# A change to a kernel

A Trainium2 kernel in raw Bass. Each change is traced through the code before it is run; then its result is given, and at the end why.

## The inputs

From the reference program:

~~~python
kernel_name = 'mk_prb_d1_jaxref_r4_2e98cc'
~~~

The reference program's inputs, by name, type and shape:

~~~text
L0_attn_x: float32 [4, 1024, 256]
L0_attn_Wq: float32 [256, 256]
L0_attn_bq: float32 [256]
L0_attn_Wk: float32 [256, 256]
L0_attn_bk: float32 [256]
L0_attn_Wv: float32 [256, 256]
L0_attn_bv: float32 [256]
L0_ffn_Wg: float32 [16, 256]
L0_ffn_We_gate: float32 [16, 128, 256]
L0_ffn_We_up: float32 [16, 128, 256]
L0_ffn_We_down: float32 [16, 256, 128]
L0_ffn_Ws_gate: float32 [512, 256]
L0_ffn_Ws_up: float32 [512, 256]
L0_ffn_Ws_down: float32 [256, 512]
L0_ffn_Wsg: float32 [1, 256]
~~~

## The kernel

This version passes the check below. Parts that the changes do not touch are left out, as marked.

~~~python
from contextlib import ExitStack
import numpy as np
import concourse.bass as bass
from concourse import mybir
F32 = mybir.dt.float32
F32R = mybir.dt.float32r
BF16 = mybir.dt.bfloat16
I32 = mybir.dt.int32
U32 = mybir.dt.uint32
ALU = mybir.AluOpType
ACT = mybir.ActivationFunctionType
X = mybir.AxisListType.X
P = 128
NB, NT, D = 4, 1024, 256
TILES = NB * NT // P
BT = NT // P
KD = D // P
NE, HID = 16, 128
SH = 512
SJ = SH // P
TOPK = 2
CT = 4
CHUNK = CT * P
NCH = TILES // CT
BLOCKS = TOPK * TILES + NE
PAIRS = BLOCKS // 2
RC = NE + 2
EPS = 1e-5
XR = 4
KEEP = 4
XF = 4
BANK = 512
HI, LO = 0, 1
PASSES = ((HI, HI), (HI, LO), (LO, HI))
def shape_constants():
# ... lines 36 to 38 left out
    before = [(e[:, None] == col[None, :] % NE) & (P // NE * c + j[:, None] < col[None, :] // NE)
              for c in range(TILES * NE // P)]
# ... lines 41 to 46 left out
    f = np.concatenate([
        np.eye(P, dtype=np.float32),
        np.tile(np.arange(NE, dtype=np.float32), (P, 1)),
        np.tile((np.arange(NE)[None, :] <= np.arange(NE)[:, None]).reshape(-1).astype(np.float32), (P, 1)),
        np.tile(np.arange(BLOCKS, dtype=np.float32), (P, 1)),
    ], axis=1)
    return f, bf
class Signal:
    def __init__(self, sem):
        self.sem, self.count = sem, 0
class Queue:
    def __init__(self):
        self.steps = []
    def __call__(self, waits, fn, signal=None, by=1):
        event = None
        if signal is not None:
            signal.count += by
            event = (signal, signal.count)
        self.steps.append(([w for w in waits if w is not None], fn, signal, by))
        return event
    def emit(self, engine):
        seen = {}
        for waits, fn, signal, by in self.steps:
            for s, value in waits:
                if seen.get(s, 0) < value:
                    engine.wait_ge(s.sem, value)
                    seen[s] = value
            ins = fn(engine)
            if signal is not None:
                ins.then_inc(signal.sem, by)
def lay_out(Wq, Wk, Wv, Wg, We_gate, We_up, We_down, Ws_gate, Ws_up, Ws_down, Wsg):
    def turned(w):
        return w.T.reshape(-1, P, w.shape[0]).transpose(1, 0, 2)
# ... lines 80 to 89 left out
def build(nc, x, bq, bk, bv, Wqkv, Wr, We, Ws, const_f, const_b, out):
    ctx = ExitStack()
    with ctx:
        top = [(nc.sbuf_base + 63) // 64 * 64]
        def region(nbytes):
            at = top[0]
            top[0] += (nbytes + 31) // 32 * 32
            assert top[0] <= nc.sbuf_usable_end, top[0]
            return at
        def at(name, off, shape, dt=F32):
            return nc.alloc_sbuf_tensor_at(name, shape, dt, offset=off)
        def own(name, shape, dt=F32):
            size = 4 if dt in (F32, F32R, I32, U32) else 2
            return at(name, region(size * int(np.prod(shape[1:]))), shape, dt)
        acc = own("acc", [P, TILES, D])
        EWC = 3 * D
# ... lines 106 to 111 left out
        ew = at("ew", r_ew, [P, NE, 2, EWC], F32R)
        sw = at("sw", r_w, [P, 2, 3 * KD * SH], F32R)
        hT = at("hT", r_h, [P, 2, SJ, CHUNK], F32R)
        stage_s = at("stage_s", r_h, [P, 3 * KD * SH])
        xT = at("xT", r_xt, [P, 2, 2, KD, CHUNK], F32R)
        xn = at("xn", r_xn, [P, CT, D])
        stage_e = at("stage_e", r_st, [P, 2, 3 * D])
        xTf = at("xTf", r_ew + 4 * 2 * EWC * 4, [P, XF, BANK])
        xn_r = at("xn_r", r_ew + 6 * 2 * EWC * 4, [P, XF, 2, D])
        xn_keep = at("xn_keep", r_ew + 8 * 2 * EWC * 4, [P, KEEP * CT, D])
        last_e = r_ew + (NE - 1) * 2 * EWC * 4
        cb_before = at("cb_before", last_e, [P, TILES * NE // P, TILES * NE], BF16)
# ... lines 124 to 159 left out
        CB = P + 2 + NE
# ... lines 161 to 167 left out
        quot = own("quot", [P, TILES])
        negm = own("negm", [P, TILES])
        std1 = own("std1", [P, TILES])
        rstd = own("rstd", [P, TILES])
        ek = own("ek", [P, TOPK, TILES])
        gap = own("gap", [P, TILES])
        score = own("score", [P, 3, TILES])
        slotf = own("slotf", [P, TOPK, TILES])
        slot = own("slot", [P, TOPK, TILES], U32)
        nblk_i = own("nblk_i", [P, 2, NE], I32)
        nblk = own("nblk", [P, 3, NE])
        tri_tmp = slot_tmp
        blk_f = own("blk_f", [P, BLOCKS])
        blk_e = own("blk_e", [P, BLOCKS], I32)
        bqk = own("bqk", [P, 2, KD])
        bqs = own("bqs", [P, KD])
        bvb = own("bvb", [P, D])
        nmax = own("nmax", [P, 2])
        lsum = own("lsum", [P, 2])
        rsum = own("rsum", [P, 2])
        stage_qkv = [at("stage_q", r_w + 20480, [P, KD * D]), at("stage_k", r_w + 22528, [P, KD * D]),
                     at("stage_v", r_xn + 2 * D * 4 * XR, [P, KD * D])]
        zero = own("zero", [P, D])
        ps = ctx.enter_context(nc.psum_tensor("ps", [P, 8, BANK], F32))
        xtab = nc.dram_tensor("xtab", (BLOCKS * P, D), F32, kind="Internal").ap()
        ytab = nc.dram_tensor("ytab", (BLOCKS * P, D), F32, kind="Internal").ap()
        def sig(name):
            return Signal(ctx.enter_context(nc.semaphore(name)))
        pe, act, dve, pool, sp = (Queue() for _ in range(5))
        x_t = x.rearrange("(i p) d -> p i d", p=P)
        out_t = out.rearrange("(i p) d -> p i d", p=P)
        s_id = sig("identity_loaded")
        s_cf, s_cb, s_ri = sig("const_f_loaded"), sig("const_b_loaded"), sig("router_loaded")
        s_x = [sig(f"x_loaded{c}") for c in range(NCH)]
        s_ss = [sig(f"shared_w_loaded{n}") for n in range(3)]
        s_bias = sig("bias_loaded")
        s_se = [sig(f"expert_w_loaded{n}") for n in range(2)]
        s_zero = sig("zero_made")
        s_zf = sig("table_zeroed")
        def load(q, dst, src, signal, waits=()):
            return q(waits, lambda e: e.dma_start(dst, src), signal, 16)
        def load_x(q, c):
            return load(q, acc[:, CT * c:CT * c + CT, :], x_t[:, CT * c:CT * c + CT, :], s_x[c])
        x_in = [load_x(sp, 0)]
        ident_in = load(act, ident, const_f[:, 0:P], s_id)
        router_ready = load(act, router[:, :, :], Wr, s_ri)
        x_in += [load_x(act, 1)]
        third = KD * SH
        shared_in = []
        for n in range(3):
            shared_in.append(load(sp, stage_s[:, n * third:(n + 1) * third], Ws[:, n * third:(n + 1) * third], s_ss[n]))
            x_in += [load_x(sp, 2 + n)]
        x_in += [load_x(sp, c) for c in range(5, NCH)]
        zero_made = pool([], lambda e: e.memset(zero[:, :], 0.0), s_zero)
        const_in = load(sp, cf[:, P:], const_f[:, P:], s_cf)
        load(sp, cb[:, :], const_b[:, 0:CB], s_cb)
        cb_in = load(sp, cb_before[:, :, :], const_b[:, CB:].rearrange("p (c n) -> p c n", n=TILES * NE), s_cb)
        for n, b in enumerate((bq, bk)):
            sp([], lambda e, n=n, b=b: e.dma_start(bqk[:, n, :], b.rearrange("(k p) -> p k", p=P),
                                                   allow_slow_non_contiguous=True), s_bias, 16)
        bias_in = load(sp, bvb[:, :], bass.AP(tensor=bv.tensor, offset=bv.offset, ap=[[0, P], [1, D]]), s_bias)
        def zero_table():
            rows = BLOCKS * P // 4
            for n in range(4):
                ev = load(sp, xtab[n * rows:(n + 1) * rows, :].rearrange("(p r) d -> p r d", p=P),
                          zero[:, :].unsqueeze(1).to_broadcast([P, rows // P, D]), s_zf, [zero_made])
            return ev
        a_hi, d_lo = sig("hi_written"), sig("lo_written")
        def split(src, hi, lo, waits, scale=None, bias=None, out_waits=()):
            if bias is not None:
                f = lambda e: e.activation(hi, src, ACT.Identity, bias=bias)
            elif scale is not None:
                f = lambda e: e.activation(hi, src, ACT.Copy, scale=scale)
            else:
                f = lambda e: e.activation(hi, src, ACT.Copy)
            hi_done = act([*waits, *out_waits], f, a_hi)
            hif = hi.bitcast(F32)
            if bias is not None:
                g = lambda e: e.scalar_tensor_tensor(out=lo, in0=src, scalar=bias, in1=hif,
                                                     op0=ALU.add, op1=ALU.subtract)
            elif scale is not None:
                g = lambda e: e.scalar_tensor_tensor(out=lo, in0=src, scalar=scale, in1=hif,
                                                     op0=ALU.mult, op1=ALU.subtract)
            else:
                g = lambda e: e.tensor_tensor(lo, src, hif, ALU.subtract)
            return dve([hi_done], g, d_lo)
        def product(dst, stationary, moving, waits, signal=None, steps=KD):
            n, total, ev = 0, steps * len(PASSES), None
            for k in range(steps):
                for a, b in PASSES:
                    last = n == total - 1
                    ev = pe(waits if n == 0 else [],
                            lambda e, a=a, b=b, k=k, n=n, last=last: e.matmul(
                                dst, stationary(a, k), moving(b, k), start=(n == 0), stop=last),
                            signal if last else None)
                    n += 1
            return ev
        def turn(dst, srcs, waits, signal):
            ev = None
            for n, s in enumerate(srcs):
                last = n == len(srcs) - 1
                ev = pe(waits if n == 0 else [],
                        lambda e, n=n, s=s: e.transpose(dst[:, n * P:(n + 1) * P], s, ident),
                        signal if last else None)
            return ev
# ... lines 273 to 275 left out
        def turn_bank():
            t_next[0] += 1
            return t_next[0] % 2
        def turn_and_split(srcs, hi, lo, waits, scale=None, out_waits=()):
            b = turn_bank()
            n = len(srcs) * P
            ready = turn(ps[:, b, :], srcs, [*waits, t_free[b]], p_t)
            t_free[b] = split(ps[:, b, 0:n], hi, lo, [ready], scale=scale, out_waits=out_waits)
            return t_free[b]
        act([zero_made], lambda e: e.activation(fetched[:, :], zero[:, 0:1], ACT.Sqrt))
        d_st, d_mv, d_var, a_std = sig("stats"), sig("mean_var"), sig("var_eps"), sig("std")
        d_rec, d_std1, d_std2, d_rstd = sig("rec_std"), sig("std_a"), sig("std_b"), sig("rstd")
        d_xn, a_xn, d_negm = sig("normed"), sig("normed_a"), sig("neg_mean")
        rstd_ev, stats_ev, std_ev, negm_ev = ([None] * NCH for _ in range(4))
        def stats(c):
            for i in range(CT * c, CT * c + CT):
                s = dve([x_in[c]], lambda e, i=i: e.bn_stats(st6[:, i, :], acc[:, i, :]), d_st)
            for i in range(CT * c, CT * c + CT):
                stats_ev[c] = dve([s], lambda e, i=i: e.bn_aggr(mv[:, i, :], st6[:, i, :]), d_mv)
        def root(*chunks):
            ts = slice(CT * chunks[0], CT * chunks[-1] + CT)
            m = stats_ev[chunks[-1]]
            v = dve([m], lambda e: e.tensor_scalar(var_q[:, ts], mv[:, ts, 1], EPS, 0.25, ALU.add, ALU.mult), d_var)
            std_ev[chunks[-1]] = act([v], lambda e: e.activation(std0[:, ts], var_q[:, ts], ACT.Sqrt), a_std)
        def inverse_std(*chunks):
            ts = slice(CT * chunks[0], CT * chunks[-1] + CT)
            r = dve([std_ev[chunks[-1]]], lambda e: e.reciprocal(quot[:, ts], std0[:, ts]), d_rec)
            r = dve([r], lambda e: e.tensor_tensor(quot[:, ts], quot[:, ts], var_q[:, ts], ALU.mult), d_std1)
            r = dve([r], lambda e: e.tensor_tensor(std1[:, ts], quot[:, ts], std0[:, ts], ALU.add), d_std2)
            r = dve([r], lambda e: e.reciprocal(rstd[:, ts], std1[:, ts]), d_rstd)
            n = dve([r], lambda e: e.scalar_tensor_tensor(
                out=negm[:, ts], in0=mv[:, ts, 0], scalar=-1.0, in1=rstd[:, ts], op0=ALU.mult, op1=ALU.mult), d_negm)
            for c in chunks:
                rstd_ev[c], negm_ev[c] = r, n
        def norm(dst, src, i, waits, signal):
            return dve([rstd_ev[i // CT], *waits], lambda e: e.tensor_scalar(
                dst, src, mv[:, i, 0:1], rstd[:, i:i + 1], ALU.subtract, ALU.mult), signal)
# ... lines 313 to 318 left out
        lg_copied, gate_scored = {}, {}
        a_th, d_sc = sig("tanh"), sig("scored")
        QT = TILES // 4
        pair_normed = {}
        def pair_tile(g, n):
            return xn_keep[:, 2 * g + n, :] if 2 * g < KEEP * CT else xn_r[:, g % XF, n, :]
        def pair_norm(g):
            i, j = 2 * g, 2 * g + 1
            free = xnr_free[g % XF] if i >= KEEP * CT else None
            by_v = norm(pair_tile(g, 0), acc[:, i, :], i, [free], d_xn)
            by_a = act([negm_ev[j // CT], free], lambda e: e.activation(
                pair_tile(g, 1), acc[:, j, :], ACT.Identity, bias=negm[:, j:j + 1], scale=rstd[:, j:j + 1]), a_xn)
            pair_normed[g] = [by_v, by_a]
        def pair_turn(g):
            r, b = g % XF, turn_bank()
            ready = turn(ps[:, b, :], [pair_tile(g, n)[:, k * P:(k + 1) * P] for n in range(2) for k in range(KD)],
                         [ident_in, *pair_normed[g], t_free[b]], p_t)
            xnr_free[r] = ready
            xf_ready[g] = act([ready, xf_free[r]], lambda e: e.activation(xTf[:, r, :], ps[:, b, :], ACT.Copy), a_xf)
            t_free[b] = xf_ready[g]
        def logits(g):
            r = g % XF
            for n, i in enumerate((2 * g, 2 * g + 1)):
                q = i // QT
                at_ = i % QT * RC
                dst = ps[:, 7, at_:at_ + RC]
                for k in range(KD):
                    src = xTf[:, r, (n * KD + k) * P:(n * KD + k + 1) * P]
                    ev = pe([xf_ready[g], router_ready, lg_copied.get(q - 1)], lambda e, dst=dst, src=src, k=k: e.matmul(
                        dst, src, router[:, k, :], start=(k == 0), stop=(k == KD - 1)),
                        p_lg if (n, k) == (1, KD - 1) else None)
            xf_free[r] = ev
            return ev
        def best_experts(q, done):
            qs = slice(q * QT, (q + 1) * QT)
            cp = lg_copied[q] = dve([done], lambda e: e.tensor_copy(
                lg[:, qs, :], ps[:, 7, 0:QT * RC].rearrange("p (t n) -> p t n", n=RC)), d_lg)
            th = act([cp], lambda e: e.activation(score[:, 2, qs], lg[:, qs, NE], ACT.Tanh, scale=0.5), a_th)
            for i in range(q * QT, (q + 1) * QT):
                m = dve([cp], lambda e, i=i: e.max(top8[:, i, :], lg[:, i, 0:NE]), d_top)
            for i in range(q * QT, (q + 1) * QT):
                n = dve([m], lambda e, i=i: e.max_index(idx8[:, i, :], top8[:, i, :], lg[:, i, 0:NE]), d_idx)
            gate_scored[q] = dve([th], lambda e: e.tensor_scalar(
                score[:, 2, qs], score[:, 2, qs], 0.5, 0.5, ALU.mult, ALU.add), d_sc)
            return n
        def shared_weights(n):
            cols = slice(n * BANK, (n + 1) * BANK)
            return split(stage_s[:, cols], sw[:, HI, cols], sw[:, LO, cols], [shared_in[n // KD]])
        stage_free = [None, None]
        ew_loaded, ew_ready = [None] * NE, [None] * NE
        def expert_load(x_):
            r = x_ % 2
            ew_loaded[x_] = load(sp, stage_e[:, r, :], We[x_], s_se[r], [stage_free[r]])
        def expert_split(x_, out_waits):
            r = x_ % 2
            ew_ready[x_] = split(stage_e[:, r, :], ew[:, x_, HI, :], ew[:, x_, LO, :], [ew_loaded[x_]], out_waits=out_waits)
            stage_free[r] = ew_ready[x_]
            if x_ + 2 < NE:
                expert_load(x_ + 2)
        d_small = sig("routing_step")
        p_small = sig("routing_product")
        def small(waits, fn):
            last = (d_small, d_small.count) if d_small.count else None
            return dve([*waits, last], fn, d_small)
        per = P // NE
        def chosen(top):
            for k in range(TOPK):
                b = small([top], lambda e, k=k: e.tensor_copy(ek[:, k, :], idx8[:, :, k]))
            g = small([], lambda e: e.tensor_tensor(gap[:, :], top8[:, :, 0], top8[:, :, 1], ALU.subtract))
            for k in range(TOPK):
                c = small([b, const_in], lambda e, k=k: e.tensor_tensor(
                    hot[:, k, :, :], iota_e.unsqueeze(1).to_broadcast([P, TILES, NE]),
                    ek[:, k, :].unsqueeze(2).to_broadcast([P, TILES, NE]), ALU.is_equal))
            both = small([c], lambda e: e.tensor_tensor(hot[:, 2, :, :], hot[:, 0, :, :], hot[:, 1, :, :], ALU.add))
            th = act([g], lambda e: e.activation(score[:, 0, :], gap[:, :], ACT.Tanh, scale=0.5), a_th)
            second = dve([th], lambda e: e.tensor_scalar(
                score[:, 1, :], score[:, 0, :], -0.5, 0.5, ALU.mult, ALU.add), d_sc)
            dve([second], lambda e: e.tensor_scalar(
                score[:, 0, :], score[:, 0, :], 0.5, 0.5, ALU.mult, ALU.add), d_sc)
            return both
        def counts(both):
            for n in range(TILES // per):
                t = pe([both, cb_in], lambda e, n=n: e.matmul(
                    ps[:, 7, n:n + 1], hot[:, 2, n * per:(n + 1) * per, :], ones, start=True, stop=True),
                    p_small if n == TILES // per - 1 else None)
            return small([t], lambda e: e.tensor_copy(
                tot_b[:, :, :], ps[:, 7, 0:TILES // per].unsqueeze(2).to_broadcast([P, TILES // per, P])))
        def ranks(tb):
            pe([down_free[0]], lambda e: e.matmul(ps[:, 6, :], earlier, hot[:, 2, :, :], start=True, stop=False))
            for n in range(TILES // per):
                r = pe([tb], lambda e, n=n: e.matmul(ps[:, 6, :], tot_b[:, n, :], cb_before[:, n, :],
                                                     start=False, stop=(n == TILES // per - 1)))
            for n in range(TILES // per):
                r = pe([tb], lambda e, n=n: e.matmul(ps[:, 7, 16:16 + NE], tot_b[:, n, :], same_e,
                                                     start=(n == 0), stop=(n == TILES // per - 1)),
                       p_small if n == TILES // per - 1 else None)
            return r
        def slots(r):
            a = small([r], lambda e: e.tensor_scalar(nblk_i[:, 0, :], ps[:, 7, 16:16 + NE], float(P - 1), None, ALU.add))
            a = small([a], lambda e: e.tensor_scalar(nblk_i[:, 1, :], nblk_i[:, 0, :], 7, None, ALU.logical_shift_right))
            nb = small([a], lambda e: e.tensor_copy(nblk[:, 0, :], nblk_i[:, 1, :]))
            tt = slot_tmp[:, 0:NE, :]
            a = small([nb], lambda e: e.tensor_tensor(
                tt, tri_e.rearrange("p (a b) -> p a b", b=NE),
                nblk[:, 0, :].unsqueeze(1).to_broadcast([P, NE, NE]), ALU.mult))
            a = small([a], lambda e: e.tensor_reduce(nblk[:, 1, :], tt, X, ALU.add))
            a = small([a], lambda e: e.tensor_tensor(nblk[:, 2, :], nblk[:, 1, :], nblk[:, 0, :], ALU.subtract))
            s = small([a], lambda e: e.scalar_tensor_tensor(
                out=slot_tmp[:, :, :], in0=nblk[:, 2, :].unsqueeze(1).to_broadcast([P, TILES, NE]), scalar=float(P),
                in1=ps[:, 6, :].rearrange("p (t n) -> p t n", n=NE), op0=ALU.mult, op1=ALU.add))
            blk2 = blk_tmp[:, 0:TILES, :]
            for k in range(TOPK):
                m = small([s], lambda e, k=k: e.tensor_tensor(blk2, slot_tmp[:, :, :], hot[:, k, :, :], ALU.mult))
                m = small([m], lambda e, k=k: e.tensor_reduce(slotf[:, k, :], blk2, X, ALU.add))
            slots_ready = small([m], lambda e: e.tensor_copy(slot[:, :, :], slotf[:, :, :]))
            return slots_ready
        def experts_of_blocks():
            m = small([], lambda e: e.tensor_tensor(
                blk_tmp[:, :, :], nblk[:, 1, :].unsqueeze(1).to_broadcast([P, BLOCKS, NE]),
                iota_b.unsqueeze(2).to_broadcast([P, BLOCKS, NE]), ALU.is_le))
            m = small([m], lambda e: e.tensor_reduce(blk_f[:, :], blk_tmp[:, :, :], X, ALU.add))
            blk_ready = small([m], lambda e: e.tensor_scalar(blk_e[:, :], blk_f[:, :], float(NE - 1), None, ALU.min))
            return blk_ready
        xT_ready = [None] * NCH
        xT_free = [None, None]
        s_sc = [[sig(f"scattered{n}") for n in range(CT)], [sig(f"scattered_kept{n}") for n in range(CT)]]
        chunk_normed = {}
        def tokens_normed(c):
            for n in range(CT):
                i = CT * c + n
                normed = norm(xn[:, n, :], acc[:, i, :], i, xn_free[n], d_xn)
            chunk_normed[c] = [normed]
        def chunk_tile(c, n):
            return xn_keep[:, CT * c + n, :] if c < KEEP else xn[:, n, :]
        def tokens_in(c):
            if c < KEEP:
                chunk_normed[c] = [ev for g in range(CT // 2 * c, CT // 2 * (c + 1)) for ev in pair_normed[g]]
            for k in range(KD):
                xT_ready[c] = turn_and_split(
                    [chunk_tile(c, n)[:, k * P:(k + 1) * P] for n in range(CT)],
                    xT[:, c % 2, HI, k, :], xT[:, c % 2, LO, k, :], chunk_normed[c],
                    out_waits=[xT_free[c % 2]])
            if c >= KEEP:
                for n in range(CT):
                    xn_free[n] = [(p_t, p_t.count)]
        def scatter(c):
            for n in range(CT):
                i = CT * c + n
                for k in range(TOPK):
                    ev = pool([slots_ready, table_zeroed, *chunk_normed[c]],
                              lambda e, i=i, n=n, k=k: e.indirect_dma_start(
                        out=xtab, out_offset=bass.IndirectOffsetOnAxis(ap=slot[:, k, i:i + 1], axis=0),
                        in_=chunk_tile(c, n), in_offset=None, bounds_check=BLOCKS * P - 1, oob_is_err=True),
                        s_sc[c < KEEP][n], 16)
                if c >= KEEP:
                    xn_free[n].append(ev)
        p_g, p_u, a_sil, d_h, p_d, d_sh = (sig(n) for n in (
            "gate", "up", "silu", "hidden", "shared_down", "shared_added"))
        a_hh, d_hl = sig("hidden_hi"), sig("hidden_lo")
        h_free = [None, None]
        h_ready = [None] * SJ
        turns = [0]
        def gate_up(c, j):
            r = turns[0] % 2
            turns[0] += 1
            bg, bu = 2 + 2 * r, 3 + 2 * r
            gcol = lambda b, k: sw[:, b, k * SH + j * P:k * SH + (j + 1) * P]
            ucol = lambda b, k: sw[:, b, (KD + k) * SH + j * P:(KD + k) * SH + (j + 1) * P]
            mov = lambda b, k: xT[:, c % 2, b, k, :]
            gate = product(ps[:, bg, :], gcol, mov, [xT_ready[c], sw_up, gu_free[r]], p_g)
            up = product(ps[:, bu, :], ucol, mov, [], p_u)
            if j == SJ - 1:
                xT_free[c % 2] = up
            s = act([gate, h_free[r]], lambda e: e.activation(sil[:, r, :], ps[:, bg, :], ACT.Silu), a_sil)
            h = dve([s, up], lambda e: e.tensor_tensor(sil[:, r, :], sil[:, r, :], ps[:, bu, :], ALU.mult), d_h)
            gu_free[r] = h
            return j, r, h
        def hidden(j, r, h):
            hi = act([h, hT_free[0]], lambda e: e.activation(hT[:, HI, j, :], sil[:, r, :], ACT.Copy), a_hh)
            h_ready[j] = dve([hi], lambda e: e.tensor_tensor(
                hT[:, LO, j, :], sil[:, r, :], hT[:, HI, j, :].bitcast(F32), ALU.subtract), d_hl)
            h_free[r] = h_ready[j]
        def down(c, m):
            b = 6 + (m if slots_done else 0)
            for n in (2 * m, 2 * m + 1):
                st = lambda a, j, n=n: hT[:, a, j, n * P:(n + 1) * P]
                mo = lambda a, j: sw[:, a, 2 * KD * SH + j * D:2 * KD * SH + (j + 1) * D]
                done = product(ps[:, b, (n % 2) * D:(n % 2 + 1) * D], st, mo,
                               [h_ready[SJ - 1], sw_all, down_free[b - 6]] if n % 2 == 0 else [], p_d, steps=SJ)
            for n in (2 * m, 2 * m + 1):
                i = CT * c + n
                down_free[b - 6] = dve(
                    [done, gate_scored[i // QT], xT_ready[c]], lambda e, i=i, n=n, b=b: e.scalar_tensor_tensor(
                        out=acc[:, i, :], in0=ps[:, b, (n % 2) * D:(n % 2 + 1) * D],
                        scalar=score[:, 2, i:i + 1], in1=acc[:, i, :], op0=ALU.mult, op1=ALU.add), d_sh)
            hT_free[0] = done
        held, late, slots_done, kept_scattered = [], list(range(NE)), [], []
        def hidden_held():
            while held:
                hidden(*held.pop(0))
        def expert_next():
            if late and slots_done:
                x_ = late.pop(0)
                expert_split(x_, [*router_done, *([] if x_ < 8 else kept_scattered if x_ < 12
                                                 else [blk_ready, (d_sc, d_sc.count)])])
        def step_up(c, j):
            held.append(gate_up(c, j))
            if j == 0 and KEEP <= c + 1 < NCH:
                tokens_normed(c + 1)
            if j >= 2 or (c, j) == (0, 1):
                hidden_held()
            if (c, j) == (0, 1):
                tokens_in(1)
            if c >= KEEP:
                expert_next()
        def step_down(c, m):
            down(c - 1, m)
            if m == 1:
                hidden_held()
                if c + 1 < NCH:
                    tokens_in(c + 1)
                    if slots_done:
                        scatter(c + 1)
                        if to_scatter:
                            to_scatter.pop(0)()
                        kept_scattered[:] = [(s, s.count) for s in s_sc[1]]
        steps = []
        for c in range(NCH):
            steps += [lambda c=c, j=j: step_up(c, j) for j in (0, 1)]
            if c > 0:
                steps += [lambda c=c, m=m: step_down(c, m) for m in range(2)]
            steps += [lambda c=c, j=j: step_up(c, j) for j in range(2, SJ)]
        gu_free = [None, None]
        stats(0)
        root(0)
        inverse_std(0)
        pair_norm(0)
        pair_norm(1)
        stats(1)
        root(1)
        inverse_std(1)
        pair_norm(2)
        for g in range(TILES // 2 + 1):
            if g < TILES // 2:
                if g < 5:
                    pair_norm(g + 3)
                pair_turn(g)
            if g == 0:
                down_free = [None, None]
                expert_load(0)
                expert_load(1)
                table_zeroed = zero_table()
                stats(2)
                root(2)
                inverse_std(2)
            elif g == 1:
                stats(3)
                root(3)
            elif g == 2:
                inverse_std(3)
            elif 4 <= g <= 7:
                stats(g)
                if g == 7:
                    root(4, 5, 6, 7)
                    inverse_std(4, 5, 6, 7)
                    pair_norm(8)
                    pair_norm(9)
            if 7 <= g < TILES // 2 - 3:
                pair_norm(g + 3)
            if 0 < g < 4:
                shared_weights(2 * g - 2)
                sw_all = shared_weights(2 * g - 1)
            if g == 2:
                sw_up = sw_all
                tokens_in(0)
            if g == 3:
                hT_free = [sw_all]
            if g > 0:
                done = logits(g - 1)
                if 2 * g % QT == 0:
                    top = best_experts(2 * g // QT - 1, done)
            if g == TILES // 2:
                both = chosen(top)
            if g > 2:
                steps.pop(0)()
        counted = counts(both)
        steps.pop(0)()
        ranked = ranks(counted)
        slots_ready = slots(ranked)
        to_scatter = [lambda c=c: scatter(c) for c in range(KEEP)]
        to_scatter.pop(0)()
        down_free = [slots_ready, slots_ready]
        router_done = [(p_lg, p_lg.count), (p_t, p_t.count)]
        slots_done.append(True)
        steps.pop(0)()
        blk_ready = experts_of_blocks()
        while steps:
            steps.pop(0)()
        assert not to_scatter and not late
        all_scattered = [(s, s.count) for s in (*s_sc[0], *s_sc[1])]
        s_xg = [sig(f"block_loaded{n}") for n in range(XR)]
        s_yg = [sig(f"block_stored{n}") for n in range(XR)]
        p_bt, p_bg, p_bh, p_by = (sig(n) for n in ("blk_turned", "blk_gate_up", "blk_h_turned", "blk_down"))
        a_bs, d_bh = sig("blk_silu"), sig("blk_hidden")
        q_by = [sig("blk_copied_v"), sig("blk_copied_a")]
        bt_free = list(t_free)
        xg_free = [(p_t, p_t.count)] * XR
        xgT_ready, h_done, hgT_ready = [None] * PAIRS, [None] * PAIRS, [None] * PAIRS
        xgT_free = [(p_u, p_u.count)] * 2
        ew_all = ew_ready[NE - 1]
        expert_of = {}
        def blk_load(b):
            q = b % XR
            return load(sp, xg[:, q, :, :], xtab[b * 2 * P:(b + 1) * 2 * P, :].rearrange("(n p) d -> p n d", p=P),
                        s_xg[q], [*all_scattered, ew_all, xg_free[q]])
        def blk_turn(b, loaded):
            r, q = b % 2, b % XR
            t = turn(ps[:, r, :], [xg[:, q, n, k * P:(k + 1) * P] for n in range(2) for k in range(KD)],
                     [loaded, bt_free[r]], p_bt)
            xg_free[q] = t
            bt_free[r] = split(ps[:, r, :], xgT[:, r, HI, :], xgT[:, r, LO, :], [t], out_waits=[xgT_free[r]])
            xgT_ready[b] = bt_free[r]
        def read_experts(e, b):
            _, values = nc.values_load_multi_w_load_instructions(
                blk_e[0:1, 2 * b:2 * b + 4], engines=[mybir.EngineType.PE], min_val=0, max_val=NE - 1,
                skip_runtime_bounds_check_because="the chip clamps each block's expert to the last one")
            for n, value in enumerate(values):
                expert_of[2 * b + n] = value
        def weights(b, n, part, c0, width):
            return ew[:, bass.ds(expert_of[2 * b + n], 1), part, c0:c0 + width].rearrange("p a c -> p (a c)")
        def blk_gate_up(b):
            r = b % 2
            if b % 2 == 0:
                pe([blk_ready], lambda e: read_experts(e, b))
            for n in range(2):
                for q, (k, (a, w)) in enumerate([(k, pw) for k in range(KD) for pw in PASSES]):
                    last = q == KD * len(PASSES) - 1
                    done = pe([xgT_ready[b], ew_all, bg_free[r]], lambda e, n=n, k=k, a=a, w=w, q=q, last=last: e.matmul(
                        ps[:, 2 + r, n * D:(n + 1) * D], xgT[:, r, a, (n * KD + k) * P:(n * KD + k + 1) * P],
                        weights(b, n, w, k * 2 * HID, 2 * HID), start=(q == 0), stop=last), p_bg if last else None)
            xgT_free[r] = done
            gu = ps[:, 2 + r, :].rearrange("p (n c) -> p n c", n=2)
            s = act([done, silg_free[r]], lambda e: e.activation(silg[:, r, :, :], gu[:, :, 0:HID], ACT.Silu), a_bs)
            h = dve([s, hg_free[r]], lambda e: e.tensor_tensor(
                hg[:, r, :, :], silg[:, r, :, :], gu[:, :, HID:2 * HID], ALU.mult), d_bh)
            silg_free[r] = bg_free[r] = h_done[b] = h
        def blk_hidden(b):
            r = b % 2
            t = turn(ps[:, 4 + r, :], [hg[:, r, n, :] for n in range(2)], [h_done[b], bh_free[r]], p_bh)
            hg_free[r] = t
            bh_free[r] = split(ps[:, 4 + r, 0:2 * P], hgT[:, r, HI, :], hgT[:, r, LO, :], [t], out_waits=[hgT_free[r]])
            hgT_ready[b] = bh_free[r]
        def blk_down(b):
# ... lines 672 to 680 left out
            if b % 2:
                by_free[r] = act([done, yg_free[y]], lambda e: e.activation(yg[:, y, :, :], src, ACT.Copy), q_by[1])
            else:
                by_free[r] = dve([done, yg_free[y]], lambda e: e.tensor_copy(yg[:, y, :, :], src), q_by[0])
            yg_free[y] = load(sp, ytab[b * 2 * P:(b + 1) * 2 * P, :].rearrange("(n p) d -> p n d", p=P),
                              yg[:, y, :, :], s_yg[y], [by_free[r]])
        SCALE = float(D) ** -0.5
# ... lines 688 to 696 left out
        def attention_weights(n):
            w_ready[n] = split(stage_qkv[n][:, :], wqkv[:, HI, n, :, :].rearrange("p k d -> p (k d)"),
                               wqkv[:, LO, n, :, :].rearrange("p k d -> p (k d)"), [wqkv_in[n]],
                               scale=SCALE if n == 0 else None)
            if n == 1:
                xr_free[0] = [w_ready[n]]
        def batch_load(b, u):
            i, r = b * BT + u * CT, min(b, u)
            half_loaded[b, u] = load(sp, xr[r][:, :, :], x_t[:, i:i + CT, :], s_xr[r], xr_free[r])
        def batch_norm(b, u):
            for n in range(CT):
                t = xr[min(b, u)][:, n, :]
                half_normed[b, u] = norm(t, t, b * BT + u * CT + n, [half_loaded[b, u]], d_xr)
        def batch_turn(b, u, k, bank, free):
            r, cols = min(b, u), slice(u * CHUNK, (u + 1) * CHUNK)
            t = turn(ps[:, bank, :], [xr[r][:, n, k * P:(k + 1) * P] for n in range(CT)],
                     [half_normed[b, u], *free], p_xr)
            xr_free[r] = [t]
            batch["xbT_ready"] = split(ps[:, bank, :], xbT[HI][:, k, cols], xbT[LO][:, k, cols], [t],
                                       out_waits=batch["xbT_free"])
            return batch["xbT_ready"]
        def first_turn(u, k, bank):
            bt_free[bank] = batch_turn(0, u, k, bank, [bt_free[bank]])
# ... lines 720 to 726 left out
        blk_turn(0, loaded[0])
        down(NCH - 1, 0)
        down(NCH - 1, 1)
        shared_done = (d_sh, d_sh.count)
        bg_free, bh_free, by_free = list(gu_free), list(gu_free), list(down_free)
        yg_free = [(p_d, p_d.count)] * XR
        hgT_free = [(p_d, p_d.count)] * 2
        silg_free = [(p_d, p_d.count)] * 2
        hg_free = [(p_d, p_d.count)] * 2
        batch["xbT_free"] = [(p_d, p_d.count)]
        wqkv_in = [load(sp, stage_qkv[n][:, :], Wqkv[:, n, :], s_wq[n], [(p_d, p_d.count), ew_all]) for n in range(3)]
        blk_turn(1, loaded[1])
        for b in range(PAIRS + 2):
# ... lines 740 to 750 left out
            if b in prepare:
                prepare[b]()
        experts_pe = (p_by, p_by.count)
        y_stored = [(s, s.count) for s in s_yg]
        p_pr, a_vhi, d_vlo, d_v = sig("projected"), sig("v_hi"), sig("v_lo"), sig("v_biased")
        ring_free = [list(bt_free), list(bg_free)]
        ring = [0]
        batch["vf_free"] = list(y_stored)
        kT_ready, v_ready, qT_ready = {}, {}, {}
        s_done, exp_done, pv_done, rs_done = {}, {}, {}, {}
        def ring_slot():
            r = ring[0] % 2
            ring[0] += 1
            return r, 2 * r
        def heads(b, u):
            r, b0 = ring_slot()
            free = ring_free[r]
            if u in (2, 3, 6, 7):
# ... lines 769 to 771 left out
                for m in range(2):
                    dt, half = (u - 2, m) if is_k else (m, u - 6)
                    cols = slice(half * CHUNK, (half + 1) * CHUNK)
                    done = product(ps[:, b0 + m, :], lambda a, k, dt=dt: wqkv[:, a, wi, k, dt * P:(dt + 1) * P],
                                   lambda a, k, cols=cols: xbT[a][:, k, cols],
                                   [batch["xbT_ready"], *w_ready, *free], p_pr)
                    read = s_done.get((b - 2) * BT + BT - 1) if is_k else s_done.get((b - 1) * BT + (half + 1) * CT - 1)
                    evs.append(split(ps[:, b0 + m, :], dest[:, HI, dt, cols], dest[:, LO, dt, cols], [done],
                                     bias=bias[:, dt:dt + 1], out_waits=[experts_pe, bq_ready, bias_in, read]))
                (kT_ready if is_k else qT_ready)[(b, u % 2)] = evs[-1]
                ring_free[r] = evs[-1:]
                if u == 7:
                    batch["xbT_free"] = [done]
            else:
# ... lines 786 to 793 left out
                ring_free[r] = [vb]
                ts = slice((u - 4) * CT, (u - 3) * CT)
                hi = act([vb, experts_pe, pv_done.get((b - 2) * BT + BT - 1)], lambda e: e.activation(
                    vv[:, b % 2, HI, ts, :], vf[:, :, :], ACT.Copy), a_vhi)
                v_ready[b] = dve([hi], lambda e: e.tensor_tensor(
                    vv[:, b % 2, LO, ts, :], vf[:, :, :], vv[:, b % 2, HI, ts, :].bitcast(F32), ALU.subtract), d_vlo)
                batch["vf_free"] = [v_ready[b]]
        def unit(b, u):
            if u < 2:
                r, b0 = ring_slot()
                for k in range(KD):
                    done = batch_turn(b, u, k, b0 + k, ring_free[r])
                ring_free[r] = [done]
            else:
                heads(b, u)
# ... lines 809 to 812 left out
        pT_ready = {}
        z_free = list(by_free)
        def scores(n):
            b, t = divmod(n, BT)
            r, b0 = ring_slot()
            w = n % 2
            for half in range(2):
                cols = slice(half * CHUNK, (half + 1) * CHUNK)
                done = product(ps[:, b0 + half, :], lambda a, k: qT[:, a, k, t * P:(t + 1) * P],
                               lambda a, k, cols=cols: kT[:, b % 2, a, k, cols],
                               [kT_ready[(b, 0)], kT_ready[(b, 1)], qT_ready[(b, t // CT)], *ring_free[r]], p_s)
            s_done[n] = done
            both = ps[:, b0:b0 + 2, :]
            m = dve([done, exp_done.get(n - 2)], lambda e: e.tensor_reduce(
                nmax[:, w:w + 1], both, mybir.AxisListType.XY, ALU.max, negate=True), d_max)
            free = [pt_read.get(n - 2), rs_done.get(n - 2), *(y_stored if n < 2 else [])]
            exp_done[n] = act([m, *free], lambda e: e.activation(
                pr[:, w, :], both.rearrange("p a b -> p (a b)"), ACT.Exp, bias=nmax[:, w:w + 1],
                accum_out=lsum[:, w:w + 1]), a_exp)
            ring_free[r] = [exp_done[n]]
        pt_read = {}
        def probs(n):
# ... lines 835 to 840 left out
            src = ps[:, 4:6, :].rearrange("p a b -> p (a b)")
            hi = act([t, pv_done.get(n - 2), experts_pe], lambda e: e.activation(pT[:, w, HI, :], src, ACT.Copy), a_pt)
            lo = dve([hi], lambda e: e.tensor_tensor(pT[:, w, LO, :], src, pT[:, w, HI, :].bitcast(F32),
                                                     ALU.subtract), d_pt)
# ... lines 845 to 847 left out
        def weigh(n):
            b, w = n // BT, n % 2
            done = product(ps[:, 6 + w, 0:D], lambda a, k: pT[:, w, a, k * P:(k + 1) * P],
                           lambda a, k: vv[:, b % 2, a, k, :], [pT_ready[n], v_ready[b], z_free[w]], p_pv, steps=BT)
            pv_done[n] = done
            z_free[w] = dve([done, rs_done[n], shared_done], lambda e: e.scalar_tensor_tensor(
                out=acc[:, n, :], in0=ps[:, 6 + w, 0:D], scalar=rsum[:, w:w + 1], in1=acc[:, n, :],
                op0=ALU.mult, op1=ALU.add), d_z)
            return z_free[w]
        s_ga = [sig(f"gathered{n}") for n in range(2)]
        d_moe = sig("experts_added")
        s_out = sig("stored")
        ys_free = [(p_bt, p_bt.count)] * 2
        def gather(i):
            r = i % 2
            for k in range(TOPK):
                ev = pool([*y_stored, ys_free[r]], lambda e, k=k: e.indirect_dma_start(
                    out=ys[:, r, k, :], out_offset=None, in_=ytab,
                    in_offset=bass.IndirectOffsetOnAxis(ap=slot[:, k, i:i + 1], axis=0),
                    bounds_check=BLOCKS * P - 1, oob_is_err=True), s_ga[r], 16)
            return ev
        def finish(i, rows, added):
            r = i % 2
            for k in range(TOPK):
                added = dve([rows, added], lambda e, k=k: e.scalar_tensor_tensor(
                    out=acc[:, i, :], in0=ys[:, r, k, :], scalar=score[:, k, i:i + 1], in1=acc[:, i, :],
                    op0=ALU.mult, op1=ALU.add), d_moe)
            ys_free[r] = added
            return load(sp, out_t[:, i, :], acc[:, i, :], s_out, [added])
        xr_free[1] = list(y_stored)
        batch_load(1, 1)
        for u in (2, 3, 6, 4):
# ... lines 880 to 885 left out
        for n in range(TILES + 2):
            if 0 < n <= TILES:
                probs(n - 1)
            if n < TILES:
                scores(n)
                for b, u in beside.get(n, []):
                    unit(b, u)
                if n == 0:
                    batch_norm(1, 1)
                b, t = n // BT + 2, n % BT
                if b < NB and t in (3, 4):
                    batch_load(b, t - 3)
                elif b < NB and t in (6, 7):
                    batch_norm(b, t - 6)
            if n > 1:
                added = weigh(n - 2)
                stored = finish(n - 2, rows[n - 2], added)
                if n < TILES:
                    rows[n] = gather(n)
        sp([stored], lambda e: e.nop())
        block = ctx.enter_context(nc.Block())
        block.sync(lambda e: sp.emit(e))
        block.scalar(lambda e: act.emit(e))
        block.gpsimd(lambda e: pool.emit(e))
        block.vector(lambda e: dve.emit(e))
        block.tensor(lambda e: pe.emit(e))
def kernel(**inputs):
# ... lines 913 to 923 left out
    for name, a in given.items():
        arrays[f"in_{name}"] = a
        args.append(nc.dram_tensor(f"in_{name}", a.shape, mybir.dt.from_np(a.dtype), kind="ExternalInput").ap())
    args.append(nc.dram_tensor("out_0", (NB * NT, D), F32, kind="ExternalOutput").ap())
# ... lines 928 to 931 left out
~~~

## The check

Each version is built for the chip and then run in the instruction-level simulator with its race detector on. The run must end, and the outputs must be finite and agree with the reference within bounds. A version can fail by a data race, a semaphore race, a deadlock, NaN or inf, wrong values, a read of memory that it has not written, or a refusal by the build. The simulator fills memory that was never written with NaN and refuses most reads of bytes that still belong to an earlier tile. The race detector takes semaphore waits and drains, with what follows from them, as order. Queue order serves between TensorE's matmuls and transposes, except in the row-tile case below; on another engine it does not order a compute instruction's write after an earlier compute instruction's read, whatever the distance. It also counts as data races, when nothing orders them, two engines on one PSUM bank and 32-partition quadrant, reads included; two matmuls from different row tiles of one tiling mode into one bank and quadrant; and two Pool instructions in which different Q7 cores both read or both write the same 16 partitions, the cores being counted from each operand's start partition. A wait on an engine's compute instruction covers its earlier compute instructions. Most reads of SBUF or PSUM bytes last written under another tensor's name are refused, padding included.

## Change 1, to the kernel above

~~~diff
--- before.py
+++ after.py
@@ -208,16 +208,16 @@
             return q(waits, lambda e: e.dma_start(dst, src), signal, 16)
         def load_x(q, c):
             return load(q, acc[:, CT * c:CT * c + CT, :], x_t[:, CT * c:CT * c + CT, :], s_x[c])
-        x_in = [load_x(sp, 0)]
+        def load_shared(n):
+            cols = slice(n * KD * SH, (n + 1) * KD * SH)
+            return load(sp, stage_s[:, cols], Ws[:, cols], s_ss[n])
         ident_in = load(act, ident, const_f[:, 0:P], s_id)
         router_ready = load(act, router[:, :, :], Wr, s_ri)
-        x_in += [load_x(act, 1)]
-        third = KD * SH
-        shared_in = []
-        for n in range(3):
-            shared_in.append(load(sp, stage_s[:, n * third:(n + 1) * third], Ws[:, n * third:(n + 1) * third], s_ss[n]))
-            x_in += [load_x(sp, 2 + n)]
-        x_in += [load_x(sp, c) for c in range(5, NCH)]
+        x_in = [load_x(sp, c) for c in range(3)]
+        shared_in = [load_shared(0)]
+        x_in.append(load_x(sp, 3))
+        shared_in += [load_shared(1), load_shared(2)]
+        x_in += [load_x(sp, c) for c in range(4, NCH)]
         zero_made = pool([], lambda e: e.memset(zero[:, :], 0.0), s_zero)
         const_in = load(sp, cf[:, P:], const_f[:, P:], s_cf)
         load(sp, cb[:, :], const_b[:, 0:CB], s_cb)
@@ -517,9 +517,9 @@
             while held:
                 hidden(*held.pop(0))
         def expert_next():
-            if late and slots_done:
+            if late and (slots_done or late[0] < 4):
                 x_ = late.pop(0)
-                expert_split(x_, [*router_done, *([] if x_ < 8 else kept_scattered if x_ < 12
+                expert_split(x_, [] if x_ < 4 else [*router_done, *([] if x_ < 8 else kept_scattered if x_ < 12
                                                  else [blk_ready, (d_sc, d_sc.count)])])
         def step_up(c, j):
             held.append(gate_up(c, j))
@@ -529,7 +529,7 @@
                 hidden_held()
             if (c, j) == (0, 1):
                 tokens_in(1)
-            if c >= KEEP:
+            if c > 0:
                 expert_next()
         def step_down(c, m):
             down(c - 1, m)
@@ -554,37 +554,25 @@
         inverse_std(0)
         pair_norm(0)
         pair_norm(1)
-        stats(1)
-        root(1)
-        inverse_std(1)
-        pair_norm(2)
         for g in range(TILES // 2 + 1):
             if g < TILES // 2:
-                if g < 5:
-                    pair_norm(g + 3)
                 pair_turn(g)
             if g == 0:
                 down_free = [None, None]
                 expert_load(0)
                 expert_load(1)
                 table_zeroed = zero_table()
-                stats(2)
-                root(2)
-                inverse_std(2)
-            elif g == 1:
-                stats(3)
-                root(3)
-            elif g == 2:
-                inverse_std(3)
+            if g < 3:
+                stats(g + 1)
+                root(g + 1)
+                inverse_std(g + 1)
             elif 4 <= g <= 7:
                 stats(g)
                 if g == 7:
                     root(4, 5, 6, 7)
                     inverse_std(4, 5, 6, 7)
-                    pair_norm(8)
-                    pair_norm(9)
-            if 7 <= g < TILES // 2 - 3:
-                pair_norm(g + 3)
+            for n in {0: (2, 3), 3: (6, 7), 7: (8, 9, 10)}.get(g, (g + 3,) if g in (1, 2) or 8 <= g < 13 else ()):
+                pair_norm(n)
             if 0 < g < 4:
                 shared_weights(2 * g - 2)
                 sw_all = shared_weights(2 * g - 1)
~~~

### Trace

1. The hunks in order.
- Loads: all x chunks go on SP. `load_shared` replaces the inline shared loads, with the same slices of `stage_s` and semaphores `s_ss[n]`. `x_in` and `shared_in` keep index order.
- `expert_next`: experts 0 to 3 may split before `slots_done`, with empty out-waits. Touches `ew[:, 0:4]` and `stage_e`.
- `step_up`: `expert_next` is called for every c > 0 instead of c >= KEEP.
- Prologue: stats, root, inverse_std and `pair_norm` are rescheduled. Touches `xn_keep`, `xn_r`, `rstd`, `negm`.

2. Loads. `x_in = [load_x(sp, c) for c in range(3)]`, then 3, then 4 to 7, gives eight events, entry c for chunk c. `shared_in` gets 0, 1, 2, and `shared_weights(n)` reads `shared_in[n // KD]` for n 0 to 5, so three entries suffice. Each signal carries one DMA of 16. Neither list has a dangling or misplaced index.

3. Are all pair norms issued after their statistics and before their turns? Before the loop: pairs 0 and 1 (chunk 0). At g=0: inverse_std(1), then pairs 2 and 3 (chunk 1). At g=1: inverse_std(2), then pair 4. At g=2: inverse_std(3), then pair 5. At g=3: pairs 6 and 7 (chunk 3). At g=7: `inverse_std(4, 5, 6, 7)`, then 8, 9, 10. At g=8 to 12: pairs 11 to 15. Each precedes its `pair_turn(g)`.

4. Slots of `xn_r`: pairs 8, 9, 10 and 11 are the first users of slots 0 to 3. Pair 12 at g=9 takes slot 0 with `xnr_free[0]` from `pair_turn(8)`, which ran in program order at g=8. Pair 15 at g=12 takes slot 3, turned at g=11. All are closed by `free = xnr_free[g % XF] if i >= KEEP * CT`. `tokens_in(0)` at g=2 and `tokens_in(1)` at g=4 find pairs 0 to 3 in `pair_normed`.

5. The step list: chunk 0 has four steps (0-3), chunk 1 six (4-9), chunk 2 six (10-15). The loop pops one for g=3 to 16, which is 14 (0-13). One more comes after `counts` (14, step_up(2,2)). Then `slots_done.append(True)`, and step 15, step_up(2,3), is popped.

6. Expert schedule by hand. c=1: experts 0, 1, 2, 3. At (2,0) to (2,2), `late[0]` is 4 and `slots_done` is empty, so nothing happens. (2,3): expert 4, with `router_done` just defined. (3,0): 5, (3,1): 6, (3,2): 7, (3,3): 8. (4,0): 9, (4,1): 10, (4,2): 11, (4,3): 12. (5,0) to (5,2): 13, 14, 15. The final assertion on `late` holds. Formerly experts 8 to 11 came at c=6.

7. Do experts 0 to 3 share bytes with something live? One expert is 2*768*4 = 6144 bytes. `xTf` starts at expert 4, `xn_r` at 6, `xn_keep` at 8, `cb_before` at 15. Nothing printed lies in experts 0 to 3; lines 124 to 159 are left out, so this stays open. `stage_e` is protected by `[stage_free[r]]` on the load and `ew_loaded` on the split.

8. Experts 4 to 7: `xTf` is 4*512*4 = 8192 bytes over experts 4 and 5, read by logits and covered by `(p_lg, p_lg.count)`. `xn_r` is 8192 bytes over experts 6 and 7, read by turns and covered by `(p_t, p_t.count)`. The logits and pair turns are all issued before `router_done`. ACT's writes of `xTf` precede those reads. Closed.

9. Experts 8 to 10 overlay `xn_keep`: 16 tiles of 1024 bytes. Expert 8 covers tiles 0-5, expert 9 bytes 6144-12287 = tiles 6-11, expert 10 bytes 12288-18431, so tiles 12-15. These tiles are read by the pool's scatters: `chunk_tile(c, n)` returns `xn_keep[:, CT * c + n, :]` for c < KEEP. Chunk 2 is tiles 8-11, chunk 3 tiles 12-15.

10. When are those scatters issued? `to_scatter.pop(0)()` runs scatter(0) straight after `slots`. Then step_down(3,1) runs scatter(4), scatter(1) and refreshes `kept_scattered`. step_down(4,1) runs scatter(5), scatter(2). step_down(5,1) runs scatter(6), scatter(3). Within a chunk the order is up 0, up 1, down 0, down 1, up 2, up 3.

11. Expert 8 at (3,3): `kept_scattered` holds the counts of scatter(0) and scatter(1), and tiles 0-5 belong to chunks 0 and 1. The PE turns of kept chunks, tokens_in(3) at step 13 included, lie under `router_done`. Ordered.

12. Expert 9 at (4,0): `kept_scattered` was last set at step_down(3,1), so its counts still cover only chunks 0 and 1. Its hi half (bytes 6144-9215) writes tiles 6, 7 and 8; the lo half writes tiles 9, 10 and 11. scatter(2), which reads tiles 8-11, is added to the pool queue later, at step_down(4,1), and is in none of the waits.

13. Does scatter(2) wait for the split instead, or anything covering it? Its waits are `[slots_ready, table_zeroed, *chunk_normed[c]]`, and chunk_normed[2] dates from the router phase. Before it on the pool is scatter(5), waiting for `tokens_normed(5)`; that is issued in step_up(4,0) before `expert_next()`, so it precedes expert 9's DVE subtract and does not cover it. The ACT copy to the hi half is covered by nothing either. The write of `ew[:, 9]` and the DMA read of `xn_keep` tiles 8-11 are therefore unordered in both directions: a data race by missing waits, whatever the timing.

14. Expert 10 at (4,1) has the same stale counts and writes tiles 12-15. scatter(3) follows scatter(6), which waits on tokens_normed(6), issued on DVE in step (5,0) after expert 10's lo subtract. That subtract waited on its hi copy. So scatter(3) is ordered after the overwrite and reads expert weights in place of normalised tokens, under another name. This second fault is certain but later.

15. Remaining places: expert 12 at (4,3) waits `blk_ready` and `d_sc`, both defined when step (2,3) has returned. `expert_load(x_ + 2)` on SP waits for splits whose waits are scatters already queued, so no cycle is seen. `kept_scattered` is non-empty when expert 8 uses it.

16. Weighing: the earliest fault is expert 9 against scatter(2), with no order at all between an ACT/DVE write and a Pool-issued DMA read. Should the write happen first in the run, the same read could instead be refused as bytes of another tensor, and scatter(3) would meet that refusal on every schedule. Since the unordered pair comes first and the race detector is on, a data race is the forecast, with the foreign-bytes read as runner-up.

Verdict before the run: it fails with a data race (chance of passing: 3 in 100).

### Result

The version read memory that it had not written, or went out of bounds.

~~~text
RuntimeError: Attempt to read data for sbuf tensor xn_keep_59 (id: 16) accessed memory that's potentially conflicting with
  - ew_50 (line 100, 
~~~

## Trying a fix

Steps 12 to 14 found it: `xn_keep_59` in the message is the source of scatter(2) or scatter(3), and `ew_50` is expert 9's or 10's early split. The message is cut within the `ew_50` line. Experts 8 to 11 must wait until `to_scatter` is empty.

~~~diff
--- before.py
+++ after.py
@@ -518,5 +518,5 @@
                 hidden(*held.pop(0))
         def expert_next():
-            if late and (slots_done or late[0] < 4):
+            if late and (late[0] < 4 or slots_done and (late[0] < 8 or not to_scatter)):
                 x_ = late.pop(0)
                 expert_split(x_, [] if x_ < 4 else [*router_done, *([] if x_ < 8 else kept_scattered if x_ < 12
~~~

`to_scatter` empties in step_down(5,1), which then refreshes `kept_scattered`. Experts 8 and 9 follow at (5,2) and (5,3), 10 to 13 at c=6, 14 and 15 at (7,0) and (7,1), so `late` ends empty. The scatters wait only for work queued earlier, so no cycle arises. The remaining risk is a left-out tensor under experts 0 to 3, whose splits carry no out-waits. That is less likely than a pass. Chance of passing: 84 in 100.

The patched version passed the check.

The pass confirms that holding position 8 onwards until `to_scatter` is empty removes this refusal; the patched version was not run on a chip. It is a cure that orders more than the fault needs, and it keeps the early splits of experts 0 to 3. "Experts 8 to 11 must wait" is too broad: expert 8 at (3,3) was ordered, and expert 11 lies past `xn_keep`. Given up are expert 8's earlier place and those of 11 to 15. Expert 9 is also held longer than its bytes need: at (4,2) the counts refreshed in step_down(4,1) would already have covered scatter(2).

## Why change 1 failed

The deciding rule is the check's refusal of a read of bytes last written under another name. A list of counts such as `kept_scattered` protects only readers issued before its last refresh.

Before the change, `if c >= KEEP:` let no expert split before (4,0), so experts 8 to 11 came at c=6, after all four kept scatters were issued and counted.

A chip, not run, would be harmed too: the code forces scatter(3) to store weights in `xtab`.

The trace in hindsight. Step 16 went wrong. Steps 9 to 14 found the cause, and their numbers recount correctly. Step 16 then chose the race because "the unordered pair comes first", which assumes without a check that the detector reports a pair before the simulator refuses a read.

Step 14 had already shown a refusal on every schedule. Step 16 even granted that scatter(2) could be refused if the write runs first. Printed code allows that order for the hi half: ACT's copy for expert 9 waits for its load, `router_done` and the old scatter counts, while scatter(2) stands on Pool behind eight scatters of chunk 5, which wait for `tokens_normed(5)`. Both faults can thus lead to a foreign-bytes read, and scatter(3)'s must.

The printed rules do not settle whether the unordered pair of expert 9 and scatter(2) is reported as a race or as a refused read, so step 16 had no ground to rank the race above that refusal. The patched version has neither fault, since all four kept scatters are in the waits before experts 8 to 11 are written.

To carry over. When a write over aliased SBUF is moved earlier, and its wait list is a snapshot refreshed elsewhere, check that every reader of those bytes has been issued and is in that snapshot, or is ordered before the write in some other way. If a later reader is ordered after the overwrite, and its read of foreign bytes is of a kind that the check refuses, as scatter(3)'s is here, it is refused on every schedule, unless another failure ends the run first.
